# Set-up phase reordered: weight transposes regrouped into eight rounds, sort and LoRA-B work moved later, and the final wait on the spread weights divided by chunk

A Trainium2 kernel in raw Bass, reviewed for correctness before it was run.

## The reference

~~~python
import numpy as np
import jax
import jax.numpy as jnp
def _softmax(x, axis=-1):
    return jax.nn.softmax(x, axis=axis)
def _gelu(x):
    return jax.nn.gelu(x, approximate=True)
def _silu(x):
    return jax.nn.silu(x)
def _sigmoid(x):
    return jax.nn.sigmoid(x)
def _layernorm(x, axis=-1, eps=1e-05):
    m = jnp.mean(x, axis=axis, keepdims=True)
    v = jnp.var(x, axis=axis, keepdims=True)
    return (x - m) / jnp.sqrt(v + eps)
def _scatter_add(tgt, idx, src, axis=0):
    return tgt.at[idx].add(src)
def _segment_sum(src, seg, n):
    return jax.ops.segment_sum(src, seg, n)
kernel_name = 'mk_adaln_ffn_d1_seqx_r8_2e0ff6'
def setup_inputs(seed: int=0):
    np.random.seed(seed)
    _w = jnp.asarray
    def _rec_inputs():
        import jax
        import jax.numpy as jnp
        _rk = jax.random.key(seed)
        x = -0.000125 + 0.9999 * jax.random.normal(jax.random.fold_in(_rk, 1), (128, 32, 512), jnp.float32)
        _lenS = 32 - jax.random.randint(jax.random.fold_in(_rk, 7), (128,), 0, max(1, 32 // 4) + 1, jnp.int32)
        _lenS2 = 32 - jax.random.randint(jax.random.fold_in(_rk, 8), (128,), 0, max(1, 32 // 4) + 1, jnp.int32)
        itok_B_3_7 = jax.random.randint(jax.random.fold_in(_rk, 11), (128,), 3, 8, jnp.int32)
        return (x, itok_B_3_7)
    x, itok_B_3_7 = _rec_inputs()
    def _L0_cond_setup():
        import jax, jax.numpy as jnp
        import numpy as np
        RANK = 16
        ALPHA = 16.0
        SCALING = ALPHA / RANK
        N_ADAPTERS = 8
        IN_F = 512
        OUT_F = 512
        BATCH = 4
        SEQ = 256
        key = jax.random.key(seed)
        kx, ka, kb, ki = jax.random.split(key, 4)
        x = jax.random.normal(kx, (BATCH, SEQ, IN_F), dtype=jnp.float32)
        A = jax.random.normal(ka, (N_ADAPTERS, OUT_F, RANK), dtype=jnp.float32) * 0.02
        B = jax.random.normal(kb, (N_ADAPTERS, RANK, IN_F), dtype=jnp.float32) * 0.02
        adapter_ids = jax.random.randint(ki, (BATCH,), 0, N_ADAPTERS, dtype=jnp.int32)
        return {'x': x, 'A': A, 'B': B, 'adapter_ids': adapter_ids}
    _L0_cond_all = _L0_cond_setup()
    _L0_cond_in = {k: v for k, v in _L0_cond_all.items() if k in ('A', 'B')}
    del _L0_cond_all
    def _L0_ffn_setup():
        import jax, jax.numpy as jnp
        import numpy as np
        D_MODEL = 512
        D_FF = 1376
        def _dequant_matmul(x, w_int, s):
            w = w_int.astype(jnp.float32) * s
            return x @ w.T
        key = jax.random.key(seed)
        ks = jax.random.split(key, 7)
        x = jax.random.normal(ks[0], (4, 256, D_MODEL), dtype=jnp.float32)
        gate_w = jax.random.randint(ks[1], (D_FF, D_MODEL), -128, 128, dtype=jnp.int32)
        up_w = jax.random.randint(ks[2], (D_FF, D_MODEL), -128, 128, dtype=jnp.int32)
        down_w = jax.random.randint(ks[3], (D_MODEL, D_FF), -128, 128, dtype=jnp.int32)
        gate_s = jax.random.uniform(ks[4], (D_FF, 1), dtype=jnp.float32) * 0.01
        up_s = jax.random.uniform(ks[5], (D_FF, 1), dtype=jnp.float32) * 0.01
        down_s = jax.random.uniform(ks[6], (D_MODEL, 1), dtype=jnp.float32) * 0.01
        return {'x': x, 'gate_w': gate_w, 'gate_s': gate_s, 'up_w': up_w, 'up_s': up_s, 'down_w': down_w, 'down_s': down_s}
    _L0_ffn_all = _L0_ffn_setup()
    _L0_ffn_in = {k: v for k, v in _L0_ffn_all.items() if k in ('gate_w', 'gate_s', 'up_w', 'up_s', 'down_w', 'down_s')}
    del _L0_ffn_all
    return {'x': x, 'itok_B_3_7': itok_B_3_7, 'L0_cond_A': _L0_cond_in['A'], 'L0_cond_B': _L0_cond_in['B'], 'L0_ffn_gate_w': _L0_ffn_in['gate_w'], 'L0_ffn_gate_s': _L0_ffn_in['gate_s'], 'L0_ffn_up_w': _L0_ffn_in['up_w'], 'L0_ffn_up_s': _L0_ffn_in['up_s'], 'L0_ffn_down_w': _L0_ffn_in['down_w'], 'L0_ffn_down_s': _L0_ffn_in['down_s']}
def reference(x, itok_B_3_7, L0_cond_A, L0_cond_B, L0_ffn_gate_w, L0_ffn_gate_s, L0_ffn_up_w, L0_ffn_up_s, L0_ffn_down_w, L0_ffn_down_s):
    import jax
    import jax.numpy as jnp
    def _L0_cond_ref(x, A, B, adapter_ids):
        import jax, jax.numpy as jnp
        import numpy as np
        RANK = 16
        ALPHA = 16.0
        SCALING = ALPHA / RANK
        N_ADAPTERS = 8
        IN_F = 512
        OUT_F = 512
        BATCH = 4
        SEQ = 256
        B_sel = B[adapter_ids]
        A_sel = A[adapter_ids]
        Bx = jnp.einsum('bni,bri->bnr', x, B_sel)
        out = jnp.einsum('bnr,bor->bno', Bx, A_sel)
        return out * SCALING
    def _L0_ffn_ref(x, gate_w, gate_s, up_w, up_s, down_w, down_s):
        import jax, jax.numpy as jnp
        import numpy as np
        D_MODEL = 512
        D_FF = 1376
        def _dequant_matmul(x, w_int, s):
            w = w_int.astype(jnp.float32) * s
            return x @ w.T
        batch, seq_len, hidden = x.shape
        x_flat = x.reshape(-1, hidden).astype(jnp.float32)
        gate = _dequant_matmul(x_flat, gate_w, gate_s)
        up = _dequant_matmul(x_flat, up_w, up_s)
        h = jax.nn.silu(gate) * up
        out = _dequant_matmul(h, down_w, down_s)
        return out.astype(x.dtype).reshape(batch, seq_len, hidden)
    x = x + _L0_ffn_ref(_L0_cond_ref(x, L0_cond_A, L0_cond_B, itok_B_3_7), L0_ffn_gate_w, L0_ffn_gate_s, L0_ffn_up_w, L0_ffn_up_s, L0_ffn_down_w, L0_ffn_down_s)
    return x
_drawn_inputs = setup_inputs
def setup_inputs(seed=0):
    import zlib
    import numpy as np
    out = dict(_drawn_inputs(seed))
    spreads = {}
    factors = {}
    for name, (base, spread) in spreads.items():
        noise = np.random.default_rng([zlib.crc32(name.encode()), seed]).standard_normal(out[name].shape)
        drawn = base * np.exp(spread * noise) if base else spread * noise
        out[name] = jnp.asarray(drawn.astype(out[name].dtype))
    for name, factor in factors.items():
        out[name] = (out[name] * factor).astype(out[name].dtype)
    return out
~~~

## The kernel before

This version passed the check below.

~~~python
from contextlib import ExitStack
import numpy as np
import concourse.bass as bass
from concourse import mybir
F32 = mybir.dt.float32
F32R = mybir.dt.float32r
BF16 = mybir.dt.bfloat16
I32 = mybir.dt.int32
ALU = mybir.AluOpType
ACT = mybir.ActivationFunctionType
AX = mybir.AxisListType
P = 128
NB, TOK, D = 128, 32, 512
NA, R = 8, 16
F = 1376
HALVES, SLOTS = 2, 4
TERMS = 4
PER = P // TOK
NG = NB // PER
DC = D // P
CW = 512
CHUNKS = [(c, min(CW, F - c)) for c in range(0, F, CW)]
NC = len(CHUNKS)
AGW = 2 * F
UNROLL = 4
IOTA, BNUM, IDENT, ADAPTER, WHI, WLO, SELHI = 0, 1, 2, 3, 4, 5, 6
SELLO = SELHI + SLOTS
NCONST = SELLO + SLOTS
NSEL = NCONST - WHI
def blocks_of(width):
    return [(o, min(P, width - o)) for o in range(0, width, P)]
def constants():
    k = np.zeros((P, NCONST * P), np.float32)
    def put(n, m):
        k[:, n * P:(n + 1) * P] = m
    put(IDENT, np.eye(P))
    src = np.arange(P)
    half, slot, rank = src // (SLOTS * R), src // R % SLOTS, src % R
    dst = np.arange(P)
    dhalf, term, drank = dst // (TERMS * R), dst // R % TERMS, dst % R
    same = (half[:, None] == dhalf) & (rank[:, None] == drank)
    put(WHI, same & (term % 2 == 0))
    put(WLO, same & (term % 2 == 1))
    for s in range(SLOTS):
        put(SELHI + s, same & (slot[:, None] == s) & (term // 2 == 0))
        put(SELLO + s, same & (slot[:, None] == s) & (term // 2 == 1))
    put(IOTA, np.arange(P)[None, :])
    put(BNUM, np.arange(P)[:, None])
    put(ADAPTER, (src // R)[:, None])
    return k.astype(mybir.dt.np(BF16))
def reached(engine, sem, count):
    if not isinstance(count, int) or count > 0:
        engine.wait_ge(sem, count)
def over_groups(engine, group):
    for k in range(UNROLL):
        group(0, 0, k)
    with engine.Fori(1, NG // UNROLL - 1) as turn:
        base = engine.snap(turn * UNROLL)
        steps = engine.snap(turn * (UNROLL * NC))
        for k in range(UNROLL):
            group(base, steps, k)
    for k in range(UNROLL):
        group(NG - UNROLL, (NG - UNROLL) * NC, k)
def program(nc, x, ids, lora_a, lora_b, gate_w, gate_s, up_w, up_s, down_w, down_s, consts, out):
    with ExitStack() as ctx:
        def sb(name, shape, dt):
            return ctx.enter_context(nc.sbuf_tensor(name, shape, dt))
        def sem(name):
            return ctx.enter_context(nc.semaphore(name))
        kb = sb("consts_bf", [P, NCONST * P], BF16)
        kf = sb("consts_f32", [P, WHI * P], F32)
        kr = sb("selectors", [P, NSEL * P], F32R)
        ident_bf = kb[:, IDENT * P:(IDENT + 1) * P]
        iota = kf[:, IOTA * P:(IOTA + 1) * P]
        batch_no = kf[:, BNUM * P:(BNUM + 1) * P]
        ident = kf[:, IDENT * P:(IDENT + 1) * P]
        adapter_of_row = kf[:, ADAPTER * P:ADAPTER * P + 1]
        def selector(n):
            return kr[:, (n - WHI) * P:(n - WHI + 1) * P]
        ids_col = sb("ids_col", [P, 1], I32)
        ids_row = sb("ids_row", [P, NB], I32)
        slot_col = sb("slot_col", [P, 1], I32)
        slot_row = sb("slot_row", [P, NB], I32)
        key_col = sb("key_col", [P, 1], F32)
        key_row = sb("key_row", [P, NB], F32)
        before = sb("before", [P, NB], F32)
        place = sb("place", [P, 1], F32)
        ids_f = sb("ids_f", [P, 1], F32)
        permute = sb("permute", [P, NB], F32)
        ids_wide = sb("ids_wide", [P, P], F32)
        order = sb("order", [1, NB], I32)
        sorted_ids = sb("sorted_ids", [1, NB], I32)
        sorted_slots = sb("sorted_slots", [1, NB], I32)
        routes = sb("routes", [1, NG, 2], I32)
        slots_wide = sb("slots_wide", [P, NB], I32)
        slots_past = sb("slots_past", [P, NB], F32)
        slot_mask = sb("slot_mask", [P, SLOTS, NB], F32)
        adapter_mask = sb("adapter_mask", [P, NB], F32)
        a_f = sb("a_f", [P, NA, DC * R], F32)
        a_hi = sb("a_hi", [P, DC, P], F32R)
        a_lo = sb("a_lo", [P, DC, P], F32R)
        b_nat = sb("b_nat", [P, D], F32)
        bt = sb("bt", [P, DC, P], F32)
        scales = sb("scales", [P, AGW], F32)
        down_scale = sb("down_scale", [P, D], F32)
        NBF = 6
        w_bf = sb("w_bf", [P, NBF, 4 * D], BF16)
        gt = sb("gt", [P, 2, DC, CW], F32R)
        ag = sb("ag", [P, 2, CW], F32)
        ag_hi = sb("ag_hi", [P, 2, CW], F32R)
        ag_lo = sb("ag_lo", [P, 2, CW], F32R)
        ag_all = sb("ag_all", [P, SLOTS * AGW], F32R)
        down_t = sb("down_t", [P, len(blocks_of(F)), D], F32R)
        x_in = sb("x_in", [P, UNROLL, D], F32)
        xt = sb("xt", [P, D], F32)
        um = sb("um", [P, P], F32)
        u_hi = sb("u_hi", [P, P], F32R)
        u_lo = sb("u_lo", [P, P], F32R)
        w = sb("w", [P, 2, P], F32R)
        w_slot = sb("w_slot", [P, 2, SLOTS, P], F32R)
        silu = sb("silu", [P, 2, CW], F32)
        h = sb("h", [P, 2, CW], F32)
        h_hi = sb("h_hi", [P, 2, CW], F32R)
        h_lo = sb("h_lo", [P, 2, CW], F32R)
        y = sb("y", [P, 2, D], F32)
        bank = [ctx.enter_context(nc.psum_tensor(f"bank{n}", [P, CW], F32)) for n in range(8)]
        gate_ps, up_ps = [bank[0], bank[2]], [bank[1], bank[3]]
        ht_ps, y_ps = bank[4], [bank[5], bank[7]]
        xt_ps, u_ps, w_ps = bank[6], bank[6][:, 0:P], bank[6][:, P:2 * P]
        wt_ps = [bank[m][:, 0:CW // 2].bitcast(BF16) for m in range(3)]
        ag_ps = bank[3]
        sel_ps = [bank[4], bank[5], bank[7]]
        sort_ps = bank[7]
        table_in = sem("table_in")
        sort_consts_in = sem("sort_consts_in")
        consts_in, ids_in, a_in, b_in = sem("consts_in"), sem("ids_in"), sem("a_in"), sem("b_in")
        scales_in = [sem("gate_scale_in"), sem("up_scale_in"), sem("down_scale_in")]
        NW = 2 * NC + DC
        w_in = [sem(f"w_in{n}") for n in range(NW)]
        sort_step, consts_ready = sem("sort_step"), sem("consts_ready")
        permute_ready, sorted_ready, order_ready = sem("permute_ready"), sem("sorted_ready"), sem("order_ready")
        bt_ready, bt_copied = sem("bt_ready"), sem("bt_copied")
        a_split = sem("a_split")
        wt_ready, wt_copied = sem("wt_ready"), [sem("wt_copied_dve"), sem("wt_copied_act")]
        ag_ready, ag_scaled, ag_hi_ready, ag_lo_ready = sem("ag_ready"), sem("ag_scaled"), sem("ag_hi_ready"), sem("ag_lo_ready")
        sel_ready, sel_copied = sem("sel_ready"), [sem("sel_copied_dve"), sem("sel_copied_act")]
        x_loaded = [sem(f"x_loaded{k}") for k in range(UNROLL)]
        xt_ready, xt_copied = sem("xt_ready"), sem("xt_copied")
        u_ready, um_ready, u_hi_ready, u_split = sem("u_ready"), sem("um_ready"), sem("u_hi_ready"), sem("u_split")
        w_ready, w_copied = sem("w_ready"), sem("w_copied")
        parts_ready = sem("parts_ready")
        gu_ready, silu_ready, h_ready = sem("gu_ready"), sem("silu_ready"), sem("h_ready")
        ht_ready, hi_ready, lo_ready = sem("ht_ready"), sem("hi_ready"), sem("lo_ready")
        down_done, y_scaled, res_ready = sem("down_done"), sem("y_scaled"), sem("res_ready")
        y_stored = [sem("y_stored0"), sem("y_stored1")]
        def w_block(n):
            if n < 2 * NC:
                return D, blocks_of(CHUNKS[n // 2][1])
            return F, [(0, P)]
        def w_parts(n):
            width, tiles = w_block(n)
            full = sum(size == P for _, size in tiles)
            parts = [(P, 0, full * width)]
            if full < len(tiles):
                parts.append((tiles[-1][1], full * width, width))
            return parts
        def wt_copies():
            for n in range(NW):
                for q in range(DC if n < 2 * NC else NC):
                    yield n, q
        WT = list(wt_copies())
        WT_FIRST = [WT.index((n, 0)) for n in range(NW)] + [len(WT)]
        DEAL = (0, 1, 1, 0, 1, 1, 0, 1)
        FRONT = 3
        def dealt(m):
            return DEAL[m % len(DEAL)]
        def copied_by(engine_no, count):
            return sum(dealt(m) == engine_no for m in range(count))
        block = ctx.enter_context(nc.Block())
        @block.sync
        def _(sp):
            sp.dma_start(ids_row[:, :], ids.rearrange("(o b) -> o b", o=1).to_broadcast([P, NB])).then_inc(ids_in, 16)
            sp.dma_start(ids_col[:, :], ids.rearrange("(b o) -> b o", o=1)).then_inc(ids_in, 16)
            sp.dma_start(kb[:, 0:WHI * P], consts[:, 0:WHI * P]).then_inc(sort_consts_in, 16)
            sp.dma_start(a_f[:, :, :], lora_a.rearrange("i (p c) r -> p i (c r)", c=DC)).then_inc(a_in, 16)
            sp.dma_start(kb[:, WHI * P:NCONST * P], consts[:, WHI * P:NCONST * P]).then_inc(consts_in, 16)
            sp.dma_start(scales[:, 0:F], gate_s.rearrange("f o -> o f").to_broadcast([P, F])).then_inc(scales_in[0], 16)
            sp.dma_start(scales[:, F:AGW], up_s.rearrange("f o -> o f").to_broadcast([P, F])).then_inc(scales_in[1], 16)
            sp.dma_start(b_nat[:, :], lora_b.rearrange("i r d -> (i r) d")).then_inc(b_in, 16)
            rows_in = x.rearrange("b n d -> (b n) d")
            rows_out = out.rearrange("b n d -> (b n) d")
            held = {use: [sp.alloc_register(f"{use}{j}") for j in range(PER)] for use in ("loaded_batch", "stored_batch")}
            def batches_of(g, use):
                sp.load(held[use], order[0:1, bass.ds(g * PER, PER)])
                return [sp.snap(r, min_val=0, max_val=NB - 1) for r in held[use]]
            def load_x(base, k, ahead):
                slot = (k + ahead) % UNROLL
                batches = batches_of(base + (k + ahead), "loaded_batch")
                if not (isinstance(base, int) and base + k + ahead < UNROLL):
                    sp.wait_ge(res_ready, base + (k + ahead + 1 - UNROLL))
                for j, b in enumerate(batches):
                    sp.dma_start(x_in[j * TOK:(j + 1) * TOK, slot, :], rows_in[bass.ds(b * TOK, TOK), :]).then_inc(x_loaded[slot], 16)
            def store_y(base, k, back):
                g = base + (k - back)
                half = (k - back) % 2
                batches = batches_of(g, "stored_batch")
                sp.wait_ge(res_ready, g + 1)
                for j, b in enumerate(batches):
                    sp.dma_start(rows_out[bass.ds(b * TOK, TOK), :], y[j * TOK:(j + 1) * TOK, half, :]).then_inc(y_stored[half], 16)
            sp.wait_ge(order_ready, 1)
            load_x(0, 0, 0)
            load_x(0, 0, 1)
            sp.dma_start(down_scale[:, :], down_s.rearrange("d o -> o d").to_broadcast([P, D])).then_inc(scales_in[2], 16)
            def group(base, steps, k):
                last = isinstance(base, int) and base + k + 2 >= NG
                if not last:
                    load_x(base, k, 2)
                if not (isinstance(base, int) and base + k == 0):
                    store_y(base, k, 1)
            over_groups(sp, group)
            store_y(NG - UNROLL, UNROLL - 1, 0)
            for half in range(2):
                sp.wait_ge(y_stored[half], 16 * PER * NG // 2)
        @block.gpsimd
        def _(pool):
            for n in range(NW):
                if n >= NBF:
                    pool.wait_ge(wt_ready, WT_FIRST[n - NBF + 1])
                if n < 2 * NC:
                    src = gate_w if n % 2 == 0 else up_w
                    f0 = CHUNKS[n // 2][0]
                    for rows, c0, cols in w_parts(n):
                        r0, tiles = f0 + c0 // D * P, cols // D
                        pool.dma_start(w_bf[0:rows, n % NBF, c0:c0 + cols].rearrange("p (t d) -> p t d", t=tiles),
                                       src[r0:r0 + rows * tiles, :].rearrange("(t p) d -> p t d", t=tiles)).then_inc(w_in[n], 16)
                else:
                    r0 = (n - 2 * NC) * P
                    pool.dma_start(w_bf[:, n % NBF, 0:F], down_w[r0:r0 + P, :]).then_inc(w_in[n], 16)
            def part_slots(base, k, ahead):
                g, par = base + (k + ahead), (k + ahead) % 2
                mask = slot_mask[:, :, bass.ds(g * PER, PER)].unsqueeze(3).to_broadcast([P, SLOTS, PER, TOK])
                pool.wait_ge(w_copied, g + 1)
                nc.gpsimd.tensor_tensor(w_slot[:, par, :, :].rearrange("p s (j t) -> p s j t", j=PER),
                                        w[:, par, :].rearrange("p (j t) -> p j t", j=PER).unsqueeze(1)
                                        .to_broadcast([P, SLOTS, PER, TOK]), mask, ALU.mult).then_inc(parts_ready, 1)
            def add_residual(base, k, back):
                half, slot = (k - back) % 2, (k - back) % UNROLL
                pool.wait_ge(y_scaled, base + (k - back + 1))
                nc.gpsimd.tensor_tensor(y[:, half, :], y[:, half, :], x_in[:, slot, :], ALU.add).then_inc(res_ready, 1)
            pool.wait_ge(order_ready, 2)
            part_slots(0, 0, 0)
            def group(base, steps, k):
                if not (isinstance(base, int) and base + k + 1 == NG):
                    part_slots(base, k, 1)
                if not (isinstance(base, int) and base + k == 0):
                    add_residual(base, k, 1)
            over_groups(pool, group)
            add_residual(NG - UNROLL, UNROLL - 1, 0)
        def wt_copy(engine_no, engine, copy, m):
            n, q = WT[m]
            engine.wait_ge(wt_ready, m + 1)
            src = wt_ps[m % 3]
            if n < 2 * NC:
                width = CHUNKS[n // 2][1]
                if n >= 2:
                    engine.wait_ge(ag_ready, n - 1)
                copy(gt[:, n % 2, q, 0:width], src[:, 0:width]).then_inc(wt_copied[engine_no], 1)
            else:
                c = n - 2 * NC
                tiles = blocks_of(CHUNKS[q][1])
                full = sum(size == P for _, size in tiles)
                k0 = CHUNKS[q][0] // P
                last = copy(down_t[:, k0:k0 + full, c * P:(c + 1) * P],
                            src[:, 0:full * P].rearrange("p (t d) -> p t d", t=full))
                if full < len(tiles):
                    size = tiles[-1][1]
                    last = copy(down_t[0:size, k0 + full, c * P:(c + 1) * P], src[0:size, full * P:(full + 1) * P])
                last.then_inc(wt_copied[engine_no], 1)
        def sel_copy(engine_no, engine, copy, m):
            n, s = divmod(m, SLOTS)
            f0, width = CHUNKS[n // 2]
            at = s * AGW + n % 2 * F + f0
            engine.wait_ge(sel_ready, m + 1)
            copy(ag_all[:, at:at + width], sel_ps[m % 3][:, 0:width]).then_inc(sel_copied[engine_no], 1)
        def prepare(engine_no, engine, copy, ag_stage, ag_low, front):
            for n in range(-1, NW):
                front(n)
                if n + 1 < NW:
                    for m in range(WT_FIRST[n + 1], WT_FIRST[n + 2]):
                        if dealt(m) == engine_no:
                            wt_copy(engine_no, engine, copy, m)
                ag_stage(n)
                if 1 <= n <= 2 * NC:
                    for m in range((n - 1) * SLOTS, n * SLOTS):
                        if dealt(m) == engine_no:
                            sel_copy(engine_no, engine, copy, m)
                ag_low(n)
        @block.scalar
        def _(act):
            def copy(dst, src):
                return nc.scalar.activation(dst, src, ACT.Copy)
            act.wait_ge(sort_consts_in, 16)
            nc.scalar.activation(silu[:, 0, 0:1], kb[:, IDENT * P:IDENT * P + 1], ACT.Silu).then_inc(table_in, 1)
            act.wait_ge(table_in, 1)
            act.wait_ge(bt_ready, 1)
            copy(bt[:, :, :].rearrange("p c m -> p (c m)"), bank[6][:, :]).then_inc(bt_copied, 1)
            def ag_stage(n):
                if 0 <= n < 2 * NC:
                    width = CHUNKS[n // 2][1]
                    act.wait_ge(ag_scaled, n + 1)
                    reached(act, sel_ready, (n - 1) * SLOTS)
                    copy(ag_hi[:, n % 2, 0:width], ag[:, n % 2, 0:width]).then_inc(ag_hi_ready, 1)
            def copy_xt(g):
                act.wait_ge(xt_ready, g + 1)
                reached(act, u_ready, g)
                copy(xt[:, :], xt_ps[:, :]).then_inc(xt_copied, 1)
            def copy_w(g, par):
                act.wait_ge(w_ready, g + 1)
                reached(act, gu_ready, NC * (g - 1))
                reached(act, parts_ready, g - 1)
                copy(w[:, par, :], w_ps).then_inc(w_copied, 1)
            prepare(1, act, copy, ag_stage, lambda n: None,
                    lambda n: copy_xt(0) if n == FRONT else copy_w(0, 0) if n == FRONT + 2 else None)
            def split_hi(s, par):
                act.wait_ge(ht_ready, s + 1)
                reached(act, down_done, s - 1)
                copy(h_hi[:, par, :], ht_ps[:, :]).then_inc(hi_ready, 1)
            def group(base, steps, k):
                g = base + k
                final = isinstance(base, int) and g + 1 == NG
                for c in range(NC):
                    s, par = steps + (k * NC + c), (NC * k + c) % 2
                    if c == 0 and not final:
                        copy_xt(g + 1)
                    if c == 2 and not final:
                        copy_w(g + 1, (k + 1) % 2)
                    width = CHUNKS[c][1]
                    act.wait_ge(gu_ready, s + 1)
                    reached(act, h_ready, s - 1)
                    nc.scalar.activation(silu[:, par, 0:width], gate_ps[par][:, 0:width], ACT.Silu).then_inc(silu_ready, 1)
                    if not (isinstance(s, int) and s == 0):
                        split_hi(s - 1, 1 - par)
            over_groups(act, group)
            split_hi(NG * NC - 1, (NG * NC - 1) % 2)
        @block.vector
        def _(dve):
            steps = [0]
            def then(instruction):
                steps[0] += 1
                instruction.then_inc(sort_step, 1)
                dve.wait_ge(sort_step, steps[0])
            dve.wait_ge(ids_in, 32)
            then(nc.vector.tensor_scalar(slot_row[:, :], ids_row[:, :], SLOTS - 1, None, ALU.bitwise_and))
            then(nc.vector.tensor_scalar(slot_col[:, :], ids_col[:, :], SLOTS - 1, None, ALU.bitwise_and))
            dve.wait_ge(sort_consts_in, 16)
            then(nc.vector.tensor_copy(kf[:, :], kb[:, 0:WHI * P]))
            then(nc.vector.scalar_tensor_tensor(key_row[:, :], slot_row[:, :], float(NB), iota, ALU.mult, ALU.add))
            then(nc.vector.scalar_tensor_tensor(key_col[:, :], slot_col[:, :], float(NB), batch_no[:, 0:1], ALU.mult, ALU.add))
            then(nc.vector.tensor_copy(ids_f[:, :], ids_col[:, :]))
            then(nc.vector.tensor_scalar(before[:, :], key_row[:, :], key_col[:, 0:1], None, ALU.is_lt))
            then(nc.vector.tensor_reduce(place[:, :], before[:, :], AX.X, ALU.add))
            nc.vector.tensor_scalar(ids_wide[:, :], iota, 0.0, ids_f[:, 0:1], ALU.mult, ALU.add)
            nc.vector.tensor_scalar(permute[:, :], iota, place[:, 0:1], None, ALU.is_equal).then_inc(permute_ready, 1)
            dve.wait_ge(sorted_ready, 1)
            nc.vector.tensor_copy(order[:, :], sort_ps[0:1, 0:NB]).then_inc(order_ready, 1)
            then(nc.vector.tensor_copy(sorted_ids[:, :], sort_ps[0:1, NB:2 * NB]))
            then(nc.vector.tensor_scalar(sorted_slots[:, :], sorted_ids[:, :], SLOTS - 1, None, ALU.bitwise_and))
            by_group = sorted_slots[:, :].rearrange("o (g j) -> o g j", j=PER)
            nc.vector.tensor_copy(routes[:, :, 0], by_group[:, :, 0])
            nc.vector.tensor_tensor(routes[:, :, 1], by_group[:, :, PER - 1], by_group[:, :, 0], ALU.subtract)
            nc.vector.tensor_scalar(adapter_mask[:, :], sort_ps[:, NB:2 * NB], adapter_of_row, None, ALU.is_equal)
            then(nc.vector.tensor_copy(slots_wide[:, :], sort_ps[:, NB:2 * NB]))
            then(nc.vector.tensor_scalar(slots_wide[:, :], slots_wide[:, :], SLOTS - 1, None, ALU.bitwise_and))
            wide = slots_wide[:, :].rearrange("p (g j) -> p g j", j=PER)
            then(nc.vector.tensor_tensor(slots_past[:, :].rearrange("p (g j) -> p g j", j=PER), wide,
                                         wide[:, :, 0:1].to_broadcast([P, NG, PER]), ALU.subtract))
            for n in range(SLOTS):
                last = nc.vector.tensor_scalar(slot_mask[:, n, :], slots_past[:, :], float(n), None, ALU.is_equal)
            last.then_inc(order_ready, 1)
            dve.wait_ge(a_in, 16)
            a_by_chunk = a_f[:, :, :].rearrange("p i (c r) -> p c i r", c=DC)
            hi, lo = (a[:, :, :].rearrange("p c (i r) -> p c i r", i=NA) for a in (a_hi, a_lo))
            then(nc.vector.tensor_copy(hi, a_by_chunk))
            nc.vector.tensor_tensor(lo, a_by_chunk, hi, ALU.subtract).then_inc(a_split, 1)
            dve.wait_ge(consts_in, 16)
            nc.vector.tensor_copy(kr[:, :], kb[:, WHI * P:NCONST * P]).then_inc(consts_ready, 1)
            def ag_stage(n):
                if n == 0:
                    dve.wait_ge(scales_in[0], 16)
                if n == 1:
                    dve.wait_ge(scales_in[1], 16)
                if 0 <= n < 2 * NC:
                    f0, width = CHUNKS[n // 2]
                    at = n % 2 * F + f0
                    dve.wait_ge(ag_ready, n + 1)
                    reached(dve, ag_lo_ready, n - 1)
                    nc.vector.tensor_tensor(ag[:, n % 2, 0:width], ag_ps[:, 0:width], scales[:, at:at + width],
                                            ALU.mult).then_inc(ag_scaled, 1)
            def ag_low(n):
                if not 0 <= n < 2 * NC:
                    return
                par, width = n % 2, CHUNKS[n // 2][1]
                dve.wait_ge(ag_hi_ready, n + 1)
                nc.vector.tensor_tensor(ag_lo[:, par, 0:width], ag[:, par, 0:width], ag_hi[:, par, 0:width],
                                        ALU.subtract).then_inc(ag_lo_ready, 1)
            def split_u(base, k, ahead):
                g = base + (k + ahead)
                mask = adapter_mask[:, bass.ds(g * PER, PER)].unsqueeze(2).to_broadcast([P, PER, TOK])
                src = u_ps.rearrange("p (j t) -> p j t", j=PER)
                dve.wait_ge(u_ready, g + 1)
                reached(dve, u_split, g)
                nc.vector.tensor_tensor(um[:, :].rearrange("p (j t) -> p j t", j=PER), src, mask, ALU.mult).then_inc(um_ready, 1)
                reached(dve, w_ready, g)
                dve.wait_ge(um_ready, g + 1)
                nc.vector.tensor_copy(u_hi[:, :], um[:, :]).then_inc(u_hi_ready, 1)
                dve.wait_ge(u_hi_ready, g + 1)
                nc.vector.tensor_tensor(u_lo[:, :], um[:, :], u_hi[:, :], ALU.subtract).then_inc(u_split, 1)
            prepare(0, dve, nc.vector.tensor_copy, ag_stage, ag_low, lambda n: split_u(0, 0, 0) if n == FRONT + 1 else None)
            dve.wait_ge(scales_in[2], 16)
            def split_lo(s, par):
                dve.wait_ge(hi_ready, s + 1)
                nc.vector.tensor_tensor(h_lo[:, par, :], ht_ps[:, :], h_hi[:, par, :], ALU.subtract).then_inc(lo_ready, 1)
            def scale_y(base, k, back):
                g, half = base + (k - back), (k - back) % 2
                dve.wait_ge(down_done, NC * (g + 1))
                if not isinstance(g, int) or g >= 2:
                    dve.wait_ge(y_stored[half], 8 * PER * (base + (k - back - half)))
                nc.vector.tensor_tensor(y[:, half, :], y_ps[half][:, :], down_scale[:, :], ALU.mult).then_inc(y_scaled, 1)
            def group(base, steps, k):
                g = base + k
                final = isinstance(base, int) and g + 1 == NG
                for c in range(NC):
                    s, par = steps + (k * NC + c), (NC * k + c) % 2
                    if c == 1 and not final:
                        split_u(base, k, 1)
                    if c == 2 and not (isinstance(g, int) and g == 0):
                        scale_y(base, k, 1)
                    width = CHUNKS[c][1]
                    dve.wait_ge(silu_ready, s + 1)
                    reached(dve, ht_ready, s - 1)
                    nc.vector.tensor_tensor(h[:, par, 0:width], silu[:, par, 0:width], up_ps[par][:, 0:width],
                                            ALU.mult).then_inc(h_ready, 1)
                    if not (isinstance(s, int) and s == 0):
                        split_lo(s - 1, 1 - par)
            over_groups(dve, group)
            split_lo(NG * NC - 1, (NG * NC - 1) % 2)
            scale_y(NG - UNROLL, UNROLL - 1, 0)
        @block.tensor
        def _(pe):
            pe.wait_ge(permute_ready, 1)
            nc.tensor.matmul(sort_ps[:, 0:NB], batch_no, permute[:, :], start=True, stop=True)
            nc.tensor.matmul(sort_ps[:, NB:2 * NB], ids_wide[:, :], permute[:, :], start=True, stop=True).then_inc(sorted_ready, 1)
            pe.wait_ge(b_in, 16)
            for c in range(DC):
                last = nc.tensor.transpose(bank[6][:, c * P:(c + 1) * P], b_nat[:, c * P:(c + 1) * P], ident)
            last.then_inc(bt_ready, 1)
            def wt_transposes(n):
                pe.wait_ge(w_in[n], 16 * len(w_parts(n)))
                for m in range(WT_FIRST[n], WT_FIRST[n + 1]):
                    q = WT[m][1]
                    if m >= 3:
                        pe.wait_ge(wt_copied[dealt(m - 3)], copied_by(dealt(m - 3), m - 2))
                    dst = wt_ps[m % 3]
                    if n < 2 * NC:
                        for t, (o, size) in enumerate(blocks_of(CHUNKS[n // 2][1])):
                            rows = w_bf[0:size, n % NBF, t * D:(t + 1) * D].rearrange("f (p c) -> f c p", c=DC)
                            last = nc.tensor.transpose(dst[:, o:o + size], rows[:, q, :],
                                                       ident_bf[0:size, 0:size])
                    else:
                        for t, (o, size) in enumerate(blocks_of(CHUNKS[q][1])):
                            at = CHUNKS[q][0] + o
                            last = nc.tensor.transpose(dst[0:size, t * P:(t + 1) * P], w_bf[:, n % NBF, at:at + size],
                                                       ident_bf)
                    last.then_inc(wt_ready, 1)
            def ag_products(n):
                if n == 0:
                    pe.wait_ge(a_split, 1)
                width = CHUNKS[n // 2][1]
                reached(pe, ag_scaled, n)
                for e in range(2):
                    pe.wait_ge(wt_copied[e], copied_by(e, WT_FIRST[n + 1]))
                for q in range(DC):
                    for part in (a_lo, a_hi):
                        last = nc.tensor.matmul(ag_ps[:, 0:width], part[:, q, :], gt[:, n % 2, q, 0:width],
                                                start=(q == 0 and part is a_lo), stop=(q == DC - 1 and part is a_hi))
                last.then_inc(ag_ready, 1)
            def spread(n):
                width = CHUNKS[n // 2][1]
                if n == 0:
                    pe.wait_ge(consts_ready, 1)
                pe.wait_ge(ag_lo_ready, n + 1)
                for s in range(SLOTS):
                    m = n * SLOTS + s
                    if m >= 3:
                        pe.wait_ge(sel_copied[dealt(m - 3)], copied_by(dealt(m - 3), m - 2))
                    elif m == 0:
                        pe.wait_ge(order_ready, 2)
                    nc.tensor.matmul(sel_ps[m % 3][:, 0:width], selector(SELHI + s), ag_hi[:, n % 2, 0:width], start=True, stop=False)
                    nc.tensor.matmul(sel_ps[m % 3][:, 0:width], selector(SELLO + s), ag_lo[:, n % 2, 0:width],
                                     start=False, stop=True).then_inc(sel_ready, 1)
            def transpose_x(base, k, ahead):
                g, slot = base + (k + ahead), (k + ahead) % UNROLL
                pe.wait_ge(x_loaded[slot], 16 * (base + (k + ahead - slot)) + 16 * PER)
                for c in range(DC):
                    last = nc.tensor.transpose(xt_ps[:, c * P:(c + 1) * P], x_in[:, slot, c * P:(c + 1) * P], ident)
                last.then_inc(xt_ready, 1)
            def down_ranks(g):
                pe.wait_ge(xt_copied, g + 1)
                for c in range(DC):
                    last = nc.tensor.matmul(u_ps, bt[:, c, :], xt[:, c * P:(c + 1) * P], start=(c == 0), stop=(c == DC - 1))
                last.then_inc(u_ready, 1)
            def spread_u(g):
                if isinstance(g, int) and g == 0:
                    pe.wait_ge(consts_ready, 1)
                pe.wait_ge(u_split, g + 1)
                nc.tensor.matmul(w_ps, selector(WHI), u_hi[:, :], start=True, stop=False)
                nc.tensor.matmul(w_ps, selector(WLO), u_lo[:, :], start=False, stop=True).then_inc(w_ready, 1)
            def front(n):
                if n == FRONT:
                    pe.wait_ge(bt_copied, 1)
                    transpose_x(0, 0, 0)
                elif n == FRONT + 1:
                    down_ranks(0)
                elif n == FRONT + 2:
                    spread_u(0)
            for n in range(-1, NW):
                front(n)
                if n + 1 < NW:
                    wt_transposes(n + 1)
                if 0 <= n < 2 * NC:
                    ag_products(n)
                if 1 <= n <= 2 * NC:
                    spread(n - 1)
            for e in range(2):
                pe.wait_ge(sel_copied[e], copied_by(e, 2 * NC * SLOTS))
                pe.wait_ge(wt_copied[e], copied_by(e, len(WT)))
            def gate_up(base, s, k, c, route):
                g, par = base + k, (NC * k + c) % 2
                f0, width = CHUNKS[c]
                first_slot, meets = route
                def products(lhs, slot, start, stop):
                    for kind, dst in ((0, gate_ps[par]), (1, up_ps[par])):
                        at = slot * AGW + (kind * F + f0)
                        last = nc.tensor.matmul(dst[:, 0:width], lhs, ag_all[:, bass.ds(at, width)], start=start, stop=stop)
                    if stop:
                        last.then_inc(gu_ready, 1)
                with pe.If(meets == 0):
                    if c == 0:
                        pe.wait_ge(w_copied, g + 1)
                    products(w[:, k % 2, :], first_slot, True, True)
                with pe.Else():
                    if c == 0:
                        pe.wait_ge(parts_ready, g + 1)
                    with pe.If(meets == 1):
                        for n in range(2):
                            products(w_slot[:, k % 2, n, :], (first_slot + n) % SLOTS, n == 0, n == 1)
                    with pe.Else():
                        for n in range(SLOTS):
                            products(w_slot[:, k % 2, n, :], (first_slot + n) % SLOTS, n == 0, n == SLOTS - 1)
            routes_held = [[pe.alloc_register(f"route{par}{n}") for n in range(2)] for par in range(2)]
            def load_route(g, par):
                pe.load(routes_held[par], routes[0:1, bass.ds(g, 1), :])
            load_route(0, 0)
            def transpose_h(s, par, c):
                pe.wait_ge(h_ready, s + 1)
                reached(pe, lo_ready, s)
                for o, size in blocks_of(CHUNKS[c][1]):
                    last = nc.tensor.transpose(ht_ps[0:size, o:o + P], h[:, par, o:o + size], ident)
                last.then_inc(ht_ready, 1)
            def down(g, half, s, par, c):
                if c == 0:
                    reached(pe, y_scaled, g - 1)
                tiles = blocks_of(CHUNKS[c][1])
                for o, size in tiles:
                    n = (CHUNKS[c][0] + o) // P
                    for part in (h_lo, h_hi):
                        last = nc.tensor.matmul(y_ps[half][:, :], part[0:size, par, o:o + P], down_t[0:size, n, :],
                                                start=(n == 0 and part is h_lo),
                                                stop=(c == NC - 1 and o == tiles[-1][0] and part is h_hi))
                last.then_inc(down_done, 1)
            def group(base, steps, k):
                g = base + k
                final = isinstance(base, int) and g + 1 == NG
                first = isinstance(base, int) and g == 0
                route = [pe.snap(r, min_val=0, max_val=SLOTS - 1) for r in routes_held[k % 2]]
                for c in range(NC):
                    s, par = steps + (k * NC + c), (NC * k + c) % 2
                    if c == 1 and not final:
                        down_ranks(g + 1)
                    if c == 2 and not final:
                        spread_u(g + 1)
                    gate_up(base, s, k, c, route)
                    if c == 0 and not final:
                        transpose_x(base, k, 1)
                    if c == 1 and not final:
                        load_route(g + 1, (k + 1) % 2)
                    if not (first and c == 0):
                        transpose_h(s - 1, 1 - par, (c - 1) % NC)
                    if not (first and c < 2):
                        down(g if c == 2 else g - 1, (k + (c == 2) + 1) % 2, s - 2, par, (c - 2) % NC)
            over_groups(pe, group)
            S = NG * NC
            transpose_h(S - 1, (S - 1) % 2, NC - 1)
            down(NG - 1, (NG - 1) % 2, S - 2, S % 2, NC - 2)
            pe.wait_ge(lo_ready, S)
            down(NG - 1, (NG - 1) % 2, S - 1, (S - 1) % 2, NC - 1)
def kernel(x, itok_B_3_7, L0_cond_A, L0_cond_B, L0_ffn_gate_w, L0_ffn_gate_s, L0_ffn_up_w, L0_ffn_up_s,
           L0_ffn_down_w, L0_ffn_down_s):
    import concourse.bacc as bacc
    from concourse.bass_utils import run_bass_kernel_spmd
    arrays = {"x_in_dram": x, "ids_dram": itok_B_3_7, "lora_a_dram": L0_cond_A, "lora_b_dram": L0_cond_B,
              "gate_w_dram": L0_ffn_gate_w, "gate_s_dram": L0_ffn_gate_s, "up_w_dram": L0_ffn_up_w,
              "up_s_dram": L0_ffn_up_s, "down_w_dram": L0_ffn_down_w, "down_s_dram": L0_ffn_down_s,
              "consts_dram": constants()}
    arrays = {name: np.ascontiguousarray(a) for name, a in arrays.items()}
    nc = bacc.Bacc("TRN2", target_bir_lowering=False, num_devices=1)
    aps = [nc.dram_tensor(name, a.shape, mybir.dt.from_np(a.dtype), kind="ExternalInput").ap() for name, a in arrays.items()]
    out = nc.dram_tensor("out_dram", (NB, TOK, D), F32, kind="ExternalOutput").ap()
    program(nc, *aps, out)
    r = run_bass_kernel_spmd(nc, [arrays], core_ids=[0])
    return r.results[0]["out_dram"]
~~~

## The change

The change shortens the preparation before the group loop. The first weight transposes no longer wait behind the sort, and the down-projection blocks are folded into the gate/up rounds instead of following them. Each round issues three transposes before the adapter-gate product and the rest after it, so the copy engines stay busy while the product runs. Before chunk 0 the first group now asks only for that chunk's spread weights, and it asks for those of the later chunks before chunk 1.

~~~diff
--- before.py
+++ after.py
@@ -163,14 +163,20 @@
             parts = [(P, 0, full * width)]
             if full < len(tiles):
                 parts.append((tiles[-1][1], full * width, width))
             return parts
-        def wt_copies():
-            for n in range(NW):
-                for q in range(DC if n < 2 * NC else NC):
-                    yield n, q
-        WT = list(wt_copies())
-        WT_FIRST = [WT.index((n, 0)) for n in range(NW)] + [len(WT)]
+        ROUNDS = range(-1, 2 * NC + 1)
+        IN_ROUND = {n: [n + 1] for n in range(-1, 2 * NC - 1)} | {2 * NC - 1: [], 2 * NC: []}
+        for n in range(DC):
+            IN_ROUND[2 * NC - 3 + min(n, 2)].append(2 * NC + n)
+        WT = []
+        WT_ROUND, WT_END = {}, {}
+        for n in ROUNDS:
+            start = len(WT)
+            for b in IN_ROUND[n]:
+                WT += [(b, q) for q in range(DC if b < 2 * NC else NC)]
+                WT_END[b] = len(WT)
+            WT_ROUND[n] = range(start, min(start + 3, len(WT))), range(min(start + 3, len(WT)), len(WT))
         DEAL = (0, 1, 1, 0, 1, 1, 0, 1)
         FRONT = 3
         def dealt(m):
             return DEAL[m % len(DEAL)]
@@ -224,9 +230,9 @@
         @block.gpsimd
         def _(pool):
             for n in range(NW):
                 if n >= NBF:
-                    pool.wait_ge(wt_ready, WT_FIRST[n - NBF + 1])
+                    pool.wait_ge(wt_ready, WT_END[n - NBF])
                 if n < 2 * NC:
                     src = gate_w if n % 2 == 0 else up_w
                     f0 = CHUNKS[n // 2][0]
                     for rows, c0, cols in w_parts(n):
@@ -282,15 +288,16 @@
             at = s * AGW + n % 2 * F + f0
             engine.wait_ge(sel_ready, m + 1)
             copy(ag_all[:, at:at + width], sel_ps[m % 3][:, 0:width]).then_inc(sel_copied[engine_no], 1)
         def prepare(engine_no, engine, copy, ag_stage, ag_low, front):
-            for n in range(-1, NW):
+            for n in ROUNDS:
                 front(n)
-                if n + 1 < NW:
-                    for m in range(WT_FIRST[n + 1], WT_FIRST[n + 2]):
-                        if dealt(m) == engine_no:
-                            wt_copy(engine_no, engine, copy, m)
+                early, late = ([m for m in part if dealt(m) == engine_no] for part in WT_ROUND[n])
+                for m in early:
+                    wt_copy(engine_no, engine, copy, m)
                 ag_stage(n)
+                for m in late:
+                    wt_copy(engine_no, engine, copy, m)
                 if 1 <= n <= 2 * NC:
                     for m in range((n - 1) * SLOTS, n * SLOTS):
                         if dealt(m) == engine_no:
                             sel_copy(engine_no, engine, copy, m)
@@ -301,10 +308,8 @@
                 return nc.scalar.activation(dst, src, ACT.Copy)
             act.wait_ge(sort_consts_in, 16)
             nc.scalar.activation(silu[:, 0, 0:1], kb[:, IDENT * P:IDENT * P + 1], ACT.Silu).then_inc(table_in, 1)
             act.wait_ge(table_in, 1)
-            act.wait_ge(bt_ready, 1)
-            copy(bt[:, :, :].rearrange("p c m -> p (c m)"), bank[6][:, :]).then_inc(bt_copied, 1)
             def ag_stage(n):
                 if 0 <= n < 2 * NC:
                     width = CHUNKS[n // 2][1]
                     act.wait_ge(ag_scaled, n + 1)
@@ -318,10 +323,17 @@
                 act.wait_ge(w_ready, g + 1)
                 reached(act, gu_ready, NC * (g - 1))
                 reached(act, parts_ready, g - 1)
                 copy(w[:, par, :], w_ps).then_inc(w_copied, 1)
-            prepare(1, act, copy, ag_stage, lambda n: None,
-                    lambda n: copy_xt(0) if n == FRONT else copy_w(0, 0) if n == FRONT + 2 else None)
+            def front(n):
+                if n == FRONT - 1:
+                    act.wait_ge(bt_ready, 1)
+                    copy(bt[:, :, :].rearrange("p c m -> p (c m)"), bank[6][:, :]).then_inc(bt_copied, 1)
+                elif n == FRONT:
+                    copy_xt(0)
+                elif n == FRONT + 2:
+                    copy_w(0, 0)
+            prepare(1, act, copy, ag_stage, lambda n: None, front)
             def split_hi(s, par):
                 act.wait_ge(ht_ready, s + 1)
                 reached(act, down_done, s - 1)
                 copy(h_hi[:, par, :], ht_ps[:, :]).then_inc(hi_ready, 1)
@@ -360,24 +372,25 @@
             then(nc.vector.tensor_scalar(before[:, :], key_row[:, :], key_col[:, 0:1], None, ALU.is_lt))
             then(nc.vector.tensor_reduce(place[:, :], before[:, :], AX.X, ALU.add))
             nc.vector.tensor_scalar(ids_wide[:, :], iota, 0.0, ids_f[:, 0:1], ALU.mult, ALU.add)
             nc.vector.tensor_scalar(permute[:, :], iota, place[:, 0:1], None, ALU.is_equal).then_inc(permute_ready, 1)
-            dve.wait_ge(sorted_ready, 1)
-            nc.vector.tensor_copy(order[:, :], sort_ps[0:1, 0:NB]).then_inc(order_ready, 1)
-            then(nc.vector.tensor_copy(sorted_ids[:, :], sort_ps[0:1, NB:2 * NB]))
-            then(nc.vector.tensor_scalar(sorted_slots[:, :], sorted_ids[:, :], SLOTS - 1, None, ALU.bitwise_and))
-            by_group = sorted_slots[:, :].rearrange("o (g j) -> o g j", j=PER)
-            nc.vector.tensor_copy(routes[:, :, 0], by_group[:, :, 0])
-            nc.vector.tensor_tensor(routes[:, :, 1], by_group[:, :, PER - 1], by_group[:, :, 0], ALU.subtract)
-            nc.vector.tensor_scalar(adapter_mask[:, :], sort_ps[:, NB:2 * NB], adapter_of_row, None, ALU.is_equal)
-            then(nc.vector.tensor_copy(slots_wide[:, :], sort_ps[:, NB:2 * NB]))
-            then(nc.vector.tensor_scalar(slots_wide[:, :], slots_wide[:, :], SLOTS - 1, None, ALU.bitwise_and))
-            wide = slots_wide[:, :].rearrange("p (g j) -> p g j", j=PER)
-            then(nc.vector.tensor_tensor(slots_past[:, :].rearrange("p (g j) -> p g j", j=PER), wide,
-                                         wide[:, :, 0:1].to_broadcast([P, NG, PER]), ALU.subtract))
-            for n in range(SLOTS):
-                last = nc.vector.tensor_scalar(slot_mask[:, n, :], slots_past[:, :], float(n), None, ALU.is_equal)
-            last.then_inc(order_ready, 1)
+            def finish_sort():
+                dve.wait_ge(sorted_ready, 1)
+                nc.vector.tensor_copy(order[:, :], sort_ps[0:1, 0:NB]).then_inc(order_ready, 1)
+                then(nc.vector.tensor_copy(sorted_ids[:, :], sort_ps[0:1, NB:2 * NB]))
+                then(nc.vector.tensor_scalar(sorted_slots[:, :], sorted_ids[:, :], SLOTS - 1, None, ALU.bitwise_and))
+                by_group = sorted_slots[:, :].rearrange("o (g j) -> o g j", j=PER)
+                nc.vector.tensor_copy(routes[:, :, 0], by_group[:, :, 0])
+                nc.vector.tensor_tensor(routes[:, :, 1], by_group[:, :, PER - 1], by_group[:, :, 0], ALU.subtract)
+                nc.vector.tensor_scalar(adapter_mask[:, :], sort_ps[:, NB:2 * NB], adapter_of_row, None, ALU.is_equal)
+                then(nc.vector.tensor_copy(slots_wide[:, :], sort_ps[:, NB:2 * NB]))
+                then(nc.vector.tensor_scalar(slots_wide[:, :], slots_wide[:, :], SLOTS - 1, None, ALU.bitwise_and))
+                wide = slots_wide[:, :].rearrange("p (g j) -> p g j", j=PER)
+                then(nc.vector.tensor_tensor(slots_past[:, :].rearrange("p (g j) -> p g j", j=PER), wide,
+                                             wide[:, :, 0:1].to_broadcast([P, NG, PER]), ALU.subtract))
+                for n in range(SLOTS):
+                    last = nc.vector.tensor_scalar(slot_mask[:, n, :], slots_past[:, :], float(n), None, ALU.is_equal)
+                last.then_inc(order_ready, 1)
             dve.wait_ge(a_in, 16)
             a_by_chunk = a_f[:, :, :].rearrange("p i (c r) -> p c i r", c=DC)
             hi, lo = (a[:, :, :].rearrange("p c (i r) -> p c i r", i=NA) for a in (a_hi, a_lo))
             then(nc.vector.tensor_copy(hi, a_by_chunk))
@@ -414,9 +427,14 @@
                 dve.wait_ge(um_ready, g + 1)
                 nc.vector.tensor_copy(u_hi[:, :], um[:, :]).then_inc(u_hi_ready, 1)
                 dve.wait_ge(u_hi_ready, g + 1)
                 nc.vector.tensor_tensor(u_lo[:, :], um[:, :], u_hi[:, :], ALU.subtract).then_inc(u_split, 1)
-            prepare(0, dve, nc.vector.tensor_copy, ag_stage, ag_low, lambda n: split_u(0, 0, 0) if n == FRONT + 1 else None)
+            def front(n):
+                if n == 0:
+                    finish_sort()
+                elif n == FRONT + 1:
+                    split_u(0, 0, 0)
+            prepare(0, dve, nc.vector.tensor_copy, ag_stage, ag_low, front)
             dve.wait_ge(scales_in[2], 16)
             def split_lo(s, par):
                 dve.wait_ge(hi_ready, s + 1)
                 nc.vector.tensor_tensor(h_lo[:, par, :], ht_ps[:, :], h_hi[:, par, :], ALU.subtract).then_inc(lo_ready, 1)
@@ -446,40 +464,37 @@
             split_lo(NG * NC - 1, (NG * NC - 1) % 2)
             scale_y(NG - UNROLL, UNROLL - 1, 0)
         @block.tensor
         def _(pe):
-            pe.wait_ge(permute_ready, 1)
-            nc.tensor.matmul(sort_ps[:, 0:NB], batch_no, permute[:, :], start=True, stop=True)
-            nc.tensor.matmul(sort_ps[:, NB:2 * NB], ids_wide[:, :], permute[:, :], start=True, stop=True).then_inc(sorted_ready, 1)
-            pe.wait_ge(b_in, 16)
-            for c in range(DC):
-                last = nc.tensor.transpose(bank[6][:, c * P:(c + 1) * P], b_nat[:, c * P:(c + 1) * P], ident)
-            last.then_inc(bt_ready, 1)
-            def wt_transposes(n):
-                pe.wait_ge(w_in[n], 16 * len(w_parts(n)))
-                for m in range(WT_FIRST[n], WT_FIRST[n + 1]):
-                    q = WT[m][1]
-                    if m >= 3:
-                        pe.wait_ge(wt_copied[dealt(m - 3)], copied_by(dealt(m - 3), m - 2))
-                    dst = wt_ps[m % 3]
-                    if n < 2 * NC:
-                        for t, (o, size) in enumerate(blocks_of(CHUNKS[n // 2][1])):
-                            rows = w_bf[0:size, n % NBF, t * D:(t + 1) * D].rearrange("f (p c) -> f c p", c=DC)
-                            last = nc.tensor.transpose(dst[:, o:o + size], rows[:, q, :],
-                                                       ident_bf[0:size, 0:size])
-                    else:
-                        for t, (o, size) in enumerate(blocks_of(CHUNKS[q][1])):
-                            at = CHUNKS[q][0] + o
-                            last = nc.tensor.transpose(dst[0:size, t * P:(t + 1) * P], w_bf[:, n % NBF, at:at + size],
-                                                       ident_bf)
-                    last.then_inc(wt_ready, 1)
+            def sort_products():
+                pe.wait_ge(permute_ready, 1)
+                nc.tensor.matmul(sort_ps[:, 0:NB], batch_no, permute[:, :], start=True, stop=True)
+                nc.tensor.matmul(sort_ps[:, NB:2 * NB], ids_wide[:, :], permute[:, :], start=True, stop=True)\
+                  .then_inc(sorted_ready, 1)
+            def wt_transposes(m):
+                n, q = WT[m]
+                if q == 0:
+                    pe.wait_ge(w_in[n], 16 * len(w_parts(n)))
+                if m >= 3:
+                    pe.wait_ge(wt_copied[dealt(m - 3)], copied_by(dealt(m - 3), m - 2))
+                dst = wt_ps[m % 3]
+                if n < 2 * NC:
+                    for t, (o, size) in enumerate(blocks_of(CHUNKS[n // 2][1])):
+                        rows = w_bf[0:size, n % NBF, t * D:(t + 1) * D].rearrange("f (p c) -> f c p", c=DC)
+                        last = nc.tensor.transpose(dst[:, o:o + size], rows[:, q, :], ident_bf[0:size, 0:size])
+                else:
+                    for t, (o, size) in enumerate(blocks_of(CHUNKS[q][1])):
+                        at = CHUNKS[q][0] + o
+                        last = nc.tensor.transpose(dst[0:size, t * P:(t + 1) * P], w_bf[:, n % NBF, at:at + size],
+                                                   ident_bf)
+                last.then_inc(wt_ready, 1)
             def ag_products(n):
                 if n == 0:
                     pe.wait_ge(a_split, 1)
                 width = CHUNKS[n // 2][1]
                 reached(pe, ag_scaled, n)
                 for e in range(2):
-                    pe.wait_ge(wt_copied[e], copied_by(e, WT_FIRST[n + 1]))
+                    pe.wait_ge(wt_copied[e], copied_by(e, WT_END[n]))
                 for q in range(DC):
                     for part in (a_lo, a_hi):
                         last = nc.tensor.matmul(ag_ps[:, 0:width], part[:, q, :], gt[:, n % 2, q, 0:width],
                                                 start=(q == 0 and part is a_lo), stop=(q == DC - 1 and part is a_hi))
@@ -515,26 +530,39 @@
                 pe.wait_ge(u_split, g + 1)
                 nc.tensor.matmul(w_ps, selector(WHI), u_hi[:, :], start=True, stop=False)
                 nc.tensor.matmul(w_ps, selector(WLO), u_lo[:, :], start=False, stop=True).then_inc(w_ready, 1)
             def front(n):
-                if n == FRONT:
+                if n == -1:
+                    pe.wait_ge(sort_consts_in, 16)
+                if n == FRONT - 1:
+                    pe.wait_ge(b_in, 16)
+                    for c in range(DC):
+                        last = nc.tensor.transpose(bank[6][:, c * P:(c + 1) * P], b_nat[:, c * P:(c + 1) * P], ident)
+                    last.then_inc(bt_ready, 1)
+                elif n == FRONT:
                     pe.wait_ge(bt_copied, 1)
                     transpose_x(0, 0, 0)
                 elif n == FRONT + 1:
                     down_ranks(0)
                 elif n == FRONT + 2:
                     spread_u(0)
-            for n in range(-1, NW):
+            for n in ROUNDS:
                 front(n)
-                if n + 1 < NW:
-                    wt_transposes(n + 1)
+                for m in WT_ROUND[n][0]:
+                    wt_transposes(m)
+                if n == -1:
+                    sort_products()
                 if 0 <= n < 2 * NC:
                     ag_products(n)
+                for m in WT_ROUND[n][1]:
+                    wt_transposes(m)
                 if 1 <= n <= 2 * NC:
                     spread(n - 1)
             for e in range(2):
-                pe.wait_ge(sel_copied[e], copied_by(e, 2 * NC * SLOTS))
                 pe.wait_ge(wt_copied[e], copied_by(e, len(WT)))
+            def spread_in_place(c):
+                for e in range(2):
+                    pe.wait_ge(sel_copied[e], copied_by(e, 2 * (c + 1) * SLOTS))
             def gate_up(base, s, k, c, route):
                 g, par = base + k, (NC * k + c) % 2
                 f0, width = CHUNKS[c]
                 first_slot, meets = route
@@ -588,8 +616,10 @@
                     if c == 1 and not final:
                         down_ranks(g + 1)
                     if c == 2 and not final:
                         spread_u(g + 1)
+                    if first:
+                        spread_in_place(0 if c == 0 else NC - 1)
                     gate_up(base, s, k, c, route)
                     if c == 0 and not final:
                         transpose_x(base, k, 1)
                     if c == 1 and not final:
~~~

## The check

The check is the build for the chip, then a run in the instruction-level simulator with its race detector on. The run must end, and the outputs must be finite and agree with the reference within bounds. The ways it can end:

A. it passes
B. a data race: two accesses to the same memory (SBUF, PSUM or DRAM) that nothing orders, a PSUM bank conflict among them
C. a semaphore race: a wait that different increments can meet, or an increment or clear that is not ordered with a wait and can change what the wait sees
D. deadlock or hang: instructions wait on each other for ever, whether the build finds the cycle, the simulator stops, or the run times out
E. NaN or inf turns up in an output or on the way
F. wrong values: finite, but they differ from the reference by more than the check allows
G. a read of memory that was never written or still holds another tile's data, or an access out of bounds
H. the build refuses the kernel: no space, an operand or instruction that the hardware rules do not allow, or a check of the builder such as low-precision accumulation
I. the chip stops the program with an error

## The review, before the run

**New order.** `NC`=3, `DC`=4, `NW`=10, and rounds run from -1 to 6. `IN_ROUND` is -1:[0], 0:[1], 1:[2], 2:[3], 3:[4,6], 4:[5,7], 5:[8,9], 6:[]. `WT` holds 36 entries. `WT_END` is 4, 8, 12, 16, 20, 27 for blocks 0–5 and 23, 30, 33, 36 for blocks 6–9. PE, ACT and DVE all walk `WT_ROUND`, so their orders agree. No use of `WT_FIRST` remains.

**`w_bf` reuse.** Blocks 6–9 reuse slots 0–3 after `wt_ready` reaches 4, 8, 12 and 16. Those values are exactly the end of blocks 0–3. Each block's `w_in` is awaited at `q == 0`, its first entry.

**Transpose banks 0–2.** Entry m waits for the copy of m-3 with `copied_by(dealt(m - 3), m - 2)`. In the early part of a round, m-3 lies in the previous round. In the late part it is at or after this round's first early entry. Copiers do early, `ag_stage`, late; PE does early, `ag_products`, late. No cycle appears, even in round 3, where m=22 waits for the copy of m=19.

**`gt` reuse.** Block n's copy waits for `ag_ready` ≥ n-1, which means product n-2 has finished. That product is in round n-2 and the copy is in round n-1. `ag_products(n)` waits for `WT_END[n]`, and all those copies belong to round n-1 or earlier.

**`ag`, `ag_hi`, `ag_lo`.** ACT's stage n waits for `sel_ready` ≥ 4(n-1), produced in PE round n-1. DVE's `ag_low(n)` waits on ACT's stage of the same round, which besides that `sel_ready` needs DVE's earlier stage. This is sound.

**Moved sort.** PE now reads `ident_bf` before `permute_ready`, but `front(-1)` waits on `sort_consts_in`. The fp32 `ident` is used only from round 2, after `sort_products` has waited on `permute_ready`, which follows the completed write of `kf`. Bank 7 is rewritten by `spread(0)` at m=2, after `order_ready` ≥ 2 at m=0. That increment closes `finish_sort` in DVE round 0. The `then` counter follows program order, so its waits still match. SP needs `order_ready` 1, also from round 0, before loading the x that PE wants in round 3.

**Bank 6.** The B transposes occur in PE round 2 and the ACT copy in ACT round 2. PE waits on `bt_copied` in round 3 before `transpose_x`. The `xt`, `u`, `w` chain then occupies rounds 3–5 in matching order on every engine. The last round is 6, so every `front` step is reached.

**Least trusted place: the loosened final wait.** PE used to wait for all 24 spread copies before the loop. It now waits for `copied_by(e, 8)` before chunk 0 of group 0, which is 3 on DVE and 5 on ACT. Spread copies m=0..7 are blocks 0 and 1: gate and up of chunk 0, all four slots. The reads at `slot * AGW + (kind * F + f0)` with `f0`=0 touch exactly those columns, whichever route is taken. Copies still in flight write columns starting at 512 or 1024 within each kind, so the bytes are disjoint.

PSUM agrees. Chunk 0 writes banks 0 and 1, whose transpose copies are all awaited. `transpose_x` writes bank 6, after `w_copied` or `parts_ready` in `gate_up`. The copies in flight read banks 4, 5 and 7. PE first writes bank 4 in `transpose_h` at c=1 and a `y_ps` bank at c=2, both after `spread_in_place(NC - 1)` has waited for all 24. Bank 3 is first overwritten at c=1, and `spread(5)` already waited for `ag_lo_ready` 6, which follows DVE's last read.

The residual worry is a detector that treats the register-addressed `ag_all` read as the whole tensor. The earlier version already issues unordered register-addressed stores to `rows_out` and passes, which suggests resolved addresses.

**Numerics and build.** Operands, accumulation order, allocations and shapes are unchanged.

Chances: A 89, B 4, C 1, D 3, E 0.5, F 1, G 0.5, H 0.5, I 0.5.

Forecast: A

## The result

The version passed the check.

## Why

The version passes because the three engines that share the transposes walk one list, and every moved piece of work sits where its waits can still be met. No run with a part left out is shown, so each slip below is reasoned from the code and marked "not run".

**One list, three walkers.** PE, ACT and DVE all take `WT_ROUND[n]`, first part before the adapter-gate stage and second part after it. In round 3 the first part is m=16..18 and the second is 19..22. PE at m=22 waits for copy 19, which DVE makes after its `ag_stage(3)`. That stage needs `ag_ready` 4, which PE's `ag_products(3)` gives before m=19. Had PE kept all its transposes before the product, it would have stood at m=22 while DVE stood at `ag_ready` 4: a deadlock (not run).

**The B copy.** ACT's copy of `bank[6]` into `bt` moved to round 2, where PE now does the B transposes. Left before `prepare`, ACT would wait for `bt_ready` while PE in round 0 waits at m=4 for copy 1, which is ACT's: a deadlock (not run).

**The sort.** `finish_sort` runs in DVE's round 0, and PE's `spread(0)` in round 1 waits for `order_ready` 2. Moved on to round 2, DVE would stand in round 1 at spread copy 0, waiting for `sel_ready` 1, while PE waits for `order_ready` 2 (not run).

**The identity.** The first transposes now precede the wait for `permute_ready`, which used to cover `ident_bf`. The new `pe.wait_ge(sort_consts_in, 16)` in `front(-1)` orders them behind the load of `kb`. Without it PE would read `kb` unordered with its DMA (not run).

**Reuse counts.** `WT_END[n - NBF]` gives the pool 4, 8, 12 and 16 for blocks 6 to 9, the ends of blocks 0 to 3. For a `gt` half, `ag_ready` ≥ n-1 puts the write of block n behind product n-2.

**The divided wait.** PE's `spread` already waits for copy m-3 before matmul m. When `spread(5)` ends, only copies 21, 22 and 23 can still be in flight. They write block 5, the up half of chunk 2, for slots 1 to 3. The first chunk of group 0 reads chunk 0 columns only, from copies 0 to 7, and `copied_by(e, 8)` asks for exactly those. The three late copies read banks 4, 5 and 7; PE at c=0 writes banks 0, 1 and 6. From c=1 on the wait is for all 24, and only then does `transpose_h` write bank 4.

A wait at c=1 for chunk 1 alone would have been enough for the columns. Bank 4 would then have rested on ACT's program order: copy 21 comes before `copy_xt(1)`, whose `xt_copied` PE awaits in `down_ranks` at c=1, and before the first Silu of the group loop, which PE awaits through `h_ready`. Whether the detector credits that order is not shown.

**Not settled.** The pass does not show how the detector treats the register-addressed read of `ag_all`, nor whether copies 21 to 23 were in fact still running at c=0. It says nothing about time gained.

## On a chip

No run on a chip is shown. The PSUM page of the Trainium skill says that two engines on one bank and quadrant at once raise a collision error, reads included; by the code, the copies that may overlap the first chunk use banks 4, 5 and 7 while PE writes 0, 1 and 6, and the increments sit on the producing instructions. How these streams overlap in real time, and whether the set-up is faster, remains open.

## The review in hindsight

The forecast was right. Two steps decided it: matching the early and late order of PE with that of the copiers, worked out at m=22 and copy 19, and counting `copied_by(e, 8)` against the columns that chunk 0 reads.

One step was looser than the code allows. The review says "Copies still in flight write columns starting at 512 or 1024 within each kind", as though any copy from 8 to 23 could be outstanding. The line `pe.wait_ge(sel_copied[dealt(m - 3)], copied_by(dealt(m - 3), m - 2))` in `spread` already makes PE wait through copy 20, so only 21 to 23 remain. The place it trusted least was safer than it said: the wait for 8 is already implied.

Its argument about the detector is also thin. Stores to `rows_out` are DMAs into DRAM, which does not show how engine reads of SBUF through a register are treated. The pass fits its guess without proving it. The chances reflected that doubt fairly.

## What to carry to other kernels

When set-up work is reordered over several engines, write out one list of trips per engine and check, for each wait, that the partner reaches the matching increment without first needing something that comes after that wait; when work moves on one engine, check whether its partner's part has to move too. When work moves ahead of an old wait, look for what that wait covered by the way, as `permute_ready` covered the identity here. When a final wait is split, list the copies still outstanding, then check both the bytes they write and the PSUM banks they read against what runs next.
